# A change to a kernel

A Trainium2 kernel in raw Bass. Each change is traced through the code before it is run; then its result is given, and at the end why.

## The inputs

From the reference program:

~~~python
kernel_name = 'mk_conv_attn_hybrid_d2_conv_nchw128_r4_2dc75a'
~~~

The reference program's inputs, by name, type and shape:

~~~text
x: float32 [4, 32, 16, 16]
L0_conv_W_fc: float32 [32, 32]
L0_conv_b_fc: float32 [32]
L0_conv_gamma: float32 [32]
L0_conv_beta: float32 [32]
L1_ffn_sigma: float32 [16]
L1_ffn_phi: float32 [1024, 16]
L1_ffn_M_u: float32 [4, 3, 32, 32]
L1_ffn_M_phi_plus: float32 [4, 16, 32, 32]
L1_ffn_M_phi_minus: float32 [4, 16, 32, 32]
L1_ffn_log_weights: float32 [4]
L1_ffn_gumbel: float32 [4]
~~~

## The kernel

This version passes the check below.

~~~python
from contextlib import ExitStack
import numpy as np
import concourse.bass as bass
from concourse import mybir
ALU = mybir.AluOpType
ACT = mybir.ActivationFunctionType
F32 = mybir.dt.float32
F16 = mybir.dt.float16
I32 = mybir.dt.int32
AX_X = mybir.AxisListType.X
B, C, T = 4, 32, 256
P = B * C
HT = T // 2
NX = 4
K = 16
NTAU = 3
PH = P // C
PA = P // C
NM = T // PH
NS = NM // PA
NG = 4
EG = C // NG
PAD = PH
BN_EPS = 1e-5
GN_EPS = 1e-5
LN_EPS = 1e-5
RADIUS2 = 16.0 ** 2
USCALE = 256.0
PTOP = 2.0 ** 15
TINY = 1e-15
IDENT, CENTER, SAME_C, REP_K = (n * P for n in range(4))
SIGN = 4 * P
COL32 = SIGN + 2
BMASK = COL32 + B
NCONST = BMASK + B * 6
P_BIAS, P_GAMMA, P_BETA, P_SIGMA, P_LOGW, P_GUMBEL = 0, 1, 2, 3, 4, 4 + NX
P_EXPERT = P_GUMBEL + NX
P_RANK = P_EXPERT + NX
P_LENS = P_RANK + NX
P_WT = P_LENS + NX
NSMALL = P_WT + P
WARM_START, WARM_SILU, WARM_STD, WARM_Z, WARM_XM, WARM_LAST = 10, 2, 2, 1, 1, 1
def stu_hybrid_kernel(nc, x, consts, small, mfilt, phi, mu, out):
    with ExitStack() as ctx:
        def sb(name, shape, dt=F32):
            return ctx.enter_context(nc.sbuf_tensor(name, shape, dt))
        sems = {}
        def sem(name):
            if name not in sems:
                sems[name] = ctx.enter_context(nc.semaphore("s_" + name))
            return sems[name]
        bank = [ctx.enter_context(nc.psum_tensor(f"bank{i}", [P, 512], F32)) for i in range(4)]
        quad = ctx.enter_context(nc.psum_tensor("quad", [P, 4, 512], F32))
        chainA, chainB, gbank = bank[0], bank[1], (bank[2][:, :], bank[3][:, :])
        x_sb = sb("x_sb", [P, T])
        cst = sb("cst", [P, NCONST])
        ident16 = sb("ident16", [P, P], F16)
        sml = sb("sml", [P, NSMALL])
        m_sb = sb("m_sb", [P, C * C])
        junk = sb("junk", [P, C * C])
        phi_sb = sb("phi_sb", [P, T])
        phis = sb("phis", [P, T])
        mu_sb = sb("mu_sb", [P, NX, C])
        mumix = sb("mumix", [P, NX, C])
        mtap = sb("mtap", [P, C])
        neghalf = sb("neghalf", [P, P], F16)
        maskhalf = sb("maskhalf", [P, B], F16)
        hq = sb("hq", [P, 2, T], F16)
        ones32 = sb("ones32", [P, P])
        busy = sb("busy", [P, 1], F16)
        spare = sb("spare", [P, 8])
        tpos = sb("tpos", [P, T])
        maskp = sb("maskp", [P, T])
        eps = sb("eps", [P, 4])
        lg = sb("lg", [P, 6 * NX])
        tiny = sb("tiny", [P, 32])
        wsum = sb("wsum", [P, 2, NX])
        rw = sb("rw", [P, P])
        mst = sb("mst", [P, C, C])
        gh = sb("gh", [P, NS, C, PA], F16)
        gl = sb("gl", [P, NS, C, PA], F16)
        g0 = sb("g0", [P, C])
        st = sb("st", [P, 8])
        h = sb("h", [P, T])
        hsq = sb("hsq", [P, T])
        thr = sb("thr", [P, 2, B])
        hb = sb("hb", [P, T])
        hgraph = sb("hgraph", [P, B, 2, T])
        deg = sb("deg", [P, 2, B])
        rdeg = sb("rdeg", [P, 2, B])
        rdegc = sb("rdegc", [P, T])
        xe = sb("xe", [P, 2, P])
        edgec = sb("edgec", [P, T])
        edget = sb("edget", [P, 2, B, C])
        conv = sb("conv", [P, T])
        cm = sb("cm", [P, T])
        bnst = sb("bnst", [P, B, 6])
        y = sb("y", [P, T])
        th = sb("th", [P, T])
        silu = sb("silu", [P, T])
        x1 = sb("x1", [P, T])
        wo = sb("wo", [P, T])
        xm = sb("xm", [P, T])
        sq = sb("sq", [P, T])
        std = sb("std", [P, 8])
        rstd = sb("rstd", [P, 8])
        rden = sb("rden", [P, 2, B])
        z = sb("z", [P, T])
        zt = sb("zt", [P, 2, B, C])
        e_sb = sb("e_sb", [P, B, 2, T])
        den = sb("den", [P, 2, B])
        o_sb = sb("o_sb", [P, T])
        t2 = sb("t2", [P, T])
        u32 = sb("u32", [P, T])
        u2 = sb("u2", [P, 2, PAD + T], F16)
        v2 = sb("v2", [P, 2, B, T], F16)
        yb = sb("yb", [P, B, T])
        res = sb("res", [P, T])
        ident = cst[:, IDENT:IDENT + P]
        logits, expl, soft, ranked, wts, onehot = (lg[:, n * NX:(n + 1) * NX] for n in range(6))
        (lmax, lsum, smax, ws, sig, sc_m, isc, p2_m, phimax, lrec, bnd, fmax, rowm, mul1, q1, bp, wsc, scm,
         length) = (tiny[:, n:n + 1] for n in range(19))
        mean, var, gstd, grstd = (st[:, n:n + 1] for n in range(4))
        bnaff = sb("bnaff", [P, 7])
        bvar, brstd, ba2, gamma2, beta2 = (bnaff[:, n + 2:n + 3] for n in range(5))
        power = sb("power", [P, 1])
        rs6 = sb("rs6", [P, 6])
        cs6 = sb("cs6", [P, 6])
        block = ctx.enter_context(nc.Block())
        mixbank = (gbank[0], chainB[:, :])
        edgebank = chainB[:, 0:T].rearrange("p (h b c) -> p h b c", h=2, b=B)
        gacc = tuple(acc.rearrange("p (s e a) -> p s e a", e=EG, a=PA)
                     for acc in (gbank[0], gbank[1], chainB[:, :], gbank[0]))
        backbank = (chainB, chainA)
        @block.sync
        def _(sp):
            sp.dma_start(x_sb[:, :], x).then_inc(sem("x_in"), 16)
            sp.dma_start(phi_sb[:, :], phi).then_inc(sem("phi_in"), 16)
            sp.dma_start(m_sb[:, :], mfilt).then_inc(sem("m_in"), 16)
            sp.dma_start(cst[:, :], consts).then_inc(sem("const_in"), 16)
            sp.dma_start(mu_sb[:, :, :], mu.rearrange("p (i f) -> p i f", i=NX)).then_inc(sem("mu_in"), 16)
            for half in range(2):
                t = slice(HT * half, HT * half + HT)
                sp.wait_ge(sem("res"), half + 1)
                sp.dma_start(out[:, t], res[:, t]).then_inc(sem("out"), 16)
            sp.wait_ge(sem("out"), 32)
        @block.gpsimd
        def _(pool):
            step = [0]
            def link(ins):
                step[0] += 1
                ins.then_inc(sem("pool_step"), 1)
                pool.wait_ge(sem("pool_step"), step[0])
            pool.memset(neghalf[:, :], -0.5).then_inc(sem("half"), 1)
            link(pool.memset(maskhalf[:, :], 0.0))
            for b in range(B):
                pool.memset(maskhalf[32 * b:32 * b + 32, b:b + 1], -0.5).then_inc(sem("half"), 1)
            pool.wait_ge(sem("half"), 1 + B)
            pool.memset(u2[:, :, 0:PAD], 0.0).then_inc(sem("zero"), 1)
            pool.memset(ones32[:, :], 1.0).then_inc(sem("ones"), 1)
            pool.iota(tpos[:, :], [[1, T]], base=0, channel_multiplier=0,
                      allow_small_or_imprecise_dtypes=True).then_inc(sem("tpos"), 1)
            pool.memset(power[:, :], -0.5).then_inc(sem("power"), 1)
            pool.wait_ge(sem("small_in"), 16)
            pool.wait_ge(sem("h"), 1)
            pool.tensor_scalar(hb[:, :], h[:, :], sml[:, P_BIAS:P_BIAS + 1], 0.0, ALU.add, ALU.add)\
                .then_inc(sem("hb"), 1)
            pool.wait_ge(sem("phi_in"), 16)
            pool.wait_ge(sem("const_in"), 16)
            pool.tensor_tensor(phis[:, :].rearrange("p (m s) -> p m s", s=2),
                               phi_sb[:, :].rearrange("p (m s) -> p m s", s=2),
                               cst[:, SIGN:SIGN + 2].unsqueeze(1).broadcast_to([P, HT, 2]), ALU.mult)\
                .then_inc(sem("phis"), 1)
            pool.wait_ge(sem("mu_in"), 16)
            pool.wait_ge(sem("wts"), 1)
            link(pool.tensor_tensor(mumix[:, :, :], mu_sb[:, :, :], wts.unsqueeze(2).broadcast_to([P, NX, C]),
                                    ALU.mult))
            link(pool.tensor_tensor(mumix[:, 0:2, :], mumix[:, 0:2, :], mumix[:, 2:4, :], ALU.add))
            link(pool.tensor_tensor(mtap[:, :], mumix[:, 0, :], mumix[:, 1, :], ALU.add))
            pool.wait_ge(sem("bn_var"), 1)
            pool.wait_ge(sem("power"), 1)
            pool.tensor_tensor(brstd, bvar, power[:, :], ALU.pow).then_inc(sem("bn_rstd"), 1)
            pool.wait_ge(sem("scale_m"), 2)
            link(pool.tensor_scalar(mtap[:, :], mtap[:, :], scm, 0.0, ALU.mult, ALU.add))
            pool.wait_ge(sem("tpos"), 1)
            pool.wait_ge(sem("length"), 1)
            pool.tensor_scalar(maskp[:, :], tpos[:, :], length, isc, ALU.is_lt, ALU.mult).then_inc(sem("mask"), 1)
            for q in range(NG):
                pool.wait_ge(sem(f"g_low{q}"), 1)
            link(pool.tensor_tensor(g0[:, :], gh[:, 0, :, 0], gl[:, 0, :, 0], ALU.add))
            link(pool.tensor_tensor(g0[:, :], g0[:, :], mtap[:, :], ALU.add))
            link(pool.tensor_scalar(gh[:, 0, :, 0], g0[:, :], 1.0, 0.0, ALU.mult, ALU.add))
            pool.tensor_tensor(gl[:, 0, :, 0], g0[:, :], gh[:, 0, :, 0], ALU.subtract).then_inc(sem("g_ready"), 1)
        @block.scalar
        def _(act):
            act.dma_start(sml[:, 0:P_WT], small[:, 0:P_WT]).then_inc(sem("small_in"), 16)
            act.dma_start(sml[:, P_WT:NSMALL], small[:, P_WT:NSMALL]).then_inc(sem("weight_in"), 16)
            loads = []
            def tables(func):
                loads.append(func)
                act.activation(spare[:, len(loads) - 1:len(loads)], eps[:, 0:1], func)
            def g_high(q):
                act.wait_ge(sem(f"g_psum{q}"), PH)
                act.activation(gh[:, :, EG * q:EG * q + EG, :], gacc[q], ACT.Copy).then_inc(sem(f"g_high{q}"), 1)
            act.wait_ge(sem("eps"), 1)
            tables(ACT.Sqrt)
            act.wait_ge(sem("gn_mv"), 1)
            act.activation(gstd, var, ACT.Sqrt, bias=eps[:, 0:1]).then_inc(sem("gn_std"), 1)
            act.wait_ge(sem("h"), 1)
            act.activation(hq[:, 0, :], h[:, :], ACT.Square).then_inc(sem("hsq_high"), 1)
            act.activation(hsq[:, :], h[:, :], ACT.Square).then_inc(sem("hsq"), 1)
            act.wait_ge(sem("small_in"), 16)
            act.activation(sig, sml[:, P_SIGMA:P_SIGMA + 1], ACT.Sqrt).then_inc(sem("sig"), 1)
            act.wait_ge(sem("sig"), 1)
            act.activation(sig, sig, ACT.Sqrt).then_inc(sem("sig"), 1)
            act.wait_ge(sem("logits"), 1)
            act.activation(expl, ranked, ACT.Exp, accum_out=lsum).then_inc(sem("expl"), 1)
            act.wait_ge(sem("xe_psum"), 1)
            act.activation(xe[:, :, :], gbank[1][:, 0:2 * P].rearrange("p (h f) -> p h f", h=2), ACT.Copy)\
               .then_inc(sem("xe"), 1)
            act.wait_ge(sem("m_in"), 16)
            act.activation(junk[:, :], m_sb[:, :], ACT.Abs, accum_out=rowm).then_inc(sem("rowm"), 1)
            def edge_rows(b):
                r = slice(32 * b, 32 * b + 32)
                act.wait_ge(sem("edge_psum"), b + 1)
                act.activation(edgec[r, :], chainA[r, 0:T], ACT.Copy).then_inc(sem("edgec"), 1)
            edge_rows(0)
            act.wait_ge(sem("mu_in"), 16)
            act.wait_ge(sem("rowm"), 1)
            act.activation(junk[:, 0:NX * C], mu_sb[:, :, :].rearrange("p i f -> p (i f)"), ACT.Abs, accum_out=mul1)\
               .then_inc(sem("rowm"), 1)
            edge_rows(1)
            act.wait_ge(sem("const_in"), 16)
            act.activation(ident16[:, :], ident, ACT.Copy).then_inc(sem("ident16"), 1)
            edge_rows(2)
            edge_rows(3)
            act.wait_ge(sem("rdegc_psum"), B)
            act.activation(rdegc[:, :], gbank[1][:, 0:T], ACT.Copy).then_inc(sem("rdegc"), 1)
            for n in range(2):
                act.wait_ge(sem("mix_psum"), n + 1)
                act.activation(mst[:, 16 * n:16 * n + 16, :], mixbank[n].rearrange("p (e d) -> p e d", d=C),
                               ACT.Copy).then_inc(sem("mst"), 1)
            act.wait_ge(sem("halves"), 1)
            act.wait_ge(sem("cm"), 1)
            act.activation(th[:, :], cm[:, :], ACT.Tanh, scale=ba2, bias=beta2).then_inc(sem("th"), 1)
            tables(ACT.Sqrt)
            act.wait_ge(sem("xm_psum"), 1)
            act.activation(sq[:, :], quad[:, 0, 0:T], ACT.Square).then_inc(sem("sq"), 1)
            act.wait_ge(sem("var_psum"), 1)
            act.activation(std[:, :], chainA[:, T:T + 2 * B], ACT.Sqrt, bias=eps[:, 2:3]).then_inc(sem("std"), 1)
            tables(ACT.Exp)
            g_high(0)
            g_high(1)
            for n in range(2):
                for b in range(B):
                    act.wait_ge(sem(f"scores{b}"), 2)
                    act.activation(e_sb[:, b, n, :], quad[:, b, n * T:(n + 1) * T], ACT.Exp,
                                   accum_out=den[:, n, b:b + 1]).then_inc(sem("exp"), 1)
            tables(ACT.Sqrt)
            act.wait_ge(sem("av"), B)
            act.activation(o_sb[:, :], chainA[:, 0:T], ACT.Copy).then_inc(sem("o"), 1)
            act.wait_ge(sem("xm_psum"), 2)
            act.activation(sq[:, :], quad[:, 0, 0:T], ACT.Square).then_inc(sem("sq"), 1)
            act.wait_ge(sem("var_psum"), 2)
            act.activation(std[:, :], chainA[:, T:T + 2 * B], ACT.Sqrt, bias=eps[:, 3:4], scale=USCALE ** -2)\
               .then_inc(sem("std"), 1)
            for b in range(2):
                act.wait_ge(sem(f"v_psum{b}"), PH)
            for half in range(2):
                t = slice(HT * half, HT * half + HT)
                act.activation(v2[:, 0, 0:2, t], quad[:, 0:2, t], ACT.Copy).then_inc(sem("v_act"), 1)
            for b in range(2):
                act.wait_ge(sem(f"v_psum{b}"), 2 * PH)
            act.activation(v2[:, 1, 0:2, :], quad[:, 0, :].rearrange("p (b t) -> p b t", b=2), ACT.Copy)\
               .then_inc(sem("v_act"), 1)
        @block.tensor
        def _(pe):
            def keep_busy(dst, count):
                for _ in range(count):
                    pe.matmul(dst, busy[:, 0:1].broadcast_to([P, P]), busy[:, 0:1].broadcast_to([P, 512]),
                              start=True, stop=True)
            def turn(dst, src, signal):
                for n in range(2):
                    mm = pe.transpose(dst[:, n * P:(n + 1) * P], src[:, n * P:(n + 1) * P], ident)
                mm.then_inc(sem(signal), 1)
            def turn_rows(dst, rows, signal, halves=(0, 1)):
                for n in halves:
                    for b in range(B):
                        mm = pe.matmul(dst[32 * b:32 * b + 32, n * P:(n + 1) * P],
                                       rows[:, n * B + b:n * B + b + 1].broadcast_to([P, C]), ident,
                                       start=True, stop=True)
                        if n == halves[-1]:
                            mm.then_inc(sem(signal), 1)
            def taps(pair):
                for e in range(EG):
                    for n in pair:
                        r = slice(32 * n, 32 * n + 32)
                        for q in range(PH):
                            mm = pe.matmul(gacc[n][32 * q:32 * q + 32, :, e, :],
                                           mst[r, EG * n + e, :], phis[r, q:T:PH], start=True, stop=True)
                            if e == EG - 1:
                                mm.then_inc(sem(f"g_psum{n}"), 1)
            def mix(n):
                pe.matmul(mixbank[n], rw[:, :], m_sb[:, 512 * n:512 * n + 512], start=True, stop=True)\
                  .then_inc(sem("mix_psum"), 1)
            pe.wait_ge(sem("busy"), 1)
            keep_busy(gbank[1], WARM_START)
            pe.wait_ge(sem("h"), 1)
            for b in range(B):
                r = slice(32 * b, 32 * b + 32)
                for n in range(2):
                    pe.matmul(quad[:, b, n * T:(n + 1) * T], h[r, n * HT:(n + 1) * HT], h[r, :],
                              start=(n == 0), stop=False, skip_group_check=True)
            pe.wait_ge(sem("half"), 1 + B)
            pe.wait_ge(sem("hsq_high"), 1)
            pe.wait_ge(sem("hsq_low"), 1)
            for n in range(2):
                for part in range(2):
                    mm = pe.matmul(gbank[0][:, n * B:(n + 1) * B], hq[:, part, n * HT:(n + 1) * HT],
                                   maskhalf[:, :], start=(part == 0), stop=(part == 1))
            mm.then_inc(sem("sqi_psum"), 1)
            for b in range(B):
                r = slice(32 * b, 32 * b + 32)
                for part in range(2):
                    mm = pe.matmul(quad[:, b, :], neghalf[r, :],
                                   hq[r, part, :].unsqueeze(1).broadcast_to([32, 2, T]),
                                   start=False, stop=(part == 1), skip_group_check=True)
                mm.then_inc(sem(f"gram{b}"), 1)
            pe.wait_ge(sem("weight_in"), 16)
            for n in range(2):
                mm = pe.matmul(gbank[1][:, n * P:(n + 1) * P], h[:, n * HT:(n + 1) * HT], sml[:, P_WT:P_WT + P],
                               start=True, stop=True)
            mm.then_inc(sem("xe_psum"), 1)
            def edge_sums(b, n):
                pe.wait_ge(sem("compare"), 2 * b + n + 1)
                mm = pe.matmul(chainA[32 * b:32 * b + 32, 0:T], xe[:, n, 32 * b:32 * b + 32], hgraph[:, b, n, :],
                               start=(n == 0), stop=(n == 1))
                if n == 1:
                    mm.then_inc(sem("edge_psum"), 1)
            def turn_edges(b, dst):
                r = slice(32 * b, 32 * b + 32)
                pe.wait_ge(sem("edgec"), b + 1)
                if b:
                    pe.wait_ge(sem("edget_psum"), b)
                for n in range(2):
                    mm = pe.matmul(dst[:, n, :], edgec[r, n * P:(n + 1) * P],
                                   cst[r, IDENT + 32 * b:IDENT + 32 * b + 32], start=True, stop=True)
                mm.then_inc(sem("edget_psum"), 1)
            pe.wait_ge(sem("xe"), 1)
            pe.wait_ge(sem("const_in"), 16)
            edge_sums(0, 0)
            edge_sums(0, 1)
            edge_sums(1, 0)
            for b in range(1, B):
                edge_sums(b, 1)
                turn_edges(b - 1, edgebank[:, :, b - 1, :])
                if b < B - 1:
                    edge_sums(b + 1, 0)
            pe.wait_ge(sem("rdeg"), 1)
            turn_rows(gbank[1], rdeg[:, :, :].rearrange("p h b -> p (h b)"), "rdegc_psum")
            turn_edges(B - 1, quad[:, 1, 0:2 * C].rearrange("p (h c) -> p h c", h=2))
            pe.wait_ge(sem("ones"), 1)
            pe.wait_ge(sem("bp"), 1)
            pe.matmul(gbank[0][:, 2 * B:2 * B + 1], ones32[:, :], bp, start=True, stop=True)\
              .then_inc(sem("bound_psum"), 1)
            pe.wait_ge(sem("edget"), 2)
            for n in range(2):
                for b in range(B):
                    mm = pe.matmul(quad[32 * b:32 * b + 32, 0, 0:T], edget[:, n, b, :], hgraph[:, b, n, :],
                                   start=(n == 0), stop=(n == 1))
                    if n == 1:
                        mm.then_inc(sem("vert_psum"), 1)
            pe.wait_ge(sem("m_in"), 16)
            pe.wait_ge(sem("rw"), 1)
            mix(0)
            mix(1)
            pe.wait_ge(sem("bnst"), 1)
            pe.matmul(chainA[:, 0:B * 6], cst[:, SAME_C:SAME_C + P], bnst[:, :, :].rearrange("p b s -> p (b s)"),
                      start=True, stop=True).then_inc(sem("bn_psum"), 1)
            pe.wait_ge(sem("phis"), 1)
            pe.wait_ge(sem("mst"), 1)
            pe.wait_ge(sem("rdegc"), 1)
            taps((0, 1))
            pe.wait_ge(sem("vert"), 1)
            pe.matmul(quad[:, 0, 0:T], cst[:, CENTER:CENTER + P], x_sb[:, :], start=True, stop=False)
            keep_busy(quad[:, 2, :], WARM_SILU)
            pe.wait_ge(sem("silu"), 1)
            pe.matmul(quad[:, 0, 0:T], cst[:, CENTER:CENTER + P], silu[:, :], start=False, stop=True)\
              .then_inc(sem("xm_psum"), 1)
            def variance(n_th):
                pe.wait_ge(sem("sq"), n_th)
                for n in range(2):
                    mm = pe.matmul(chainA[:, T + n * B:T + (n + 1) * B], sq[:, n * P:(n + 1) * P],
                                   cst[:, COL32:COL32 + B], start=True, stop=True)
                mm.then_inc(sem("var_psum"), 1)
            keep_busy(quad[:, 2, :], WARM_XM)
            variance(1)
            keep_busy(quad[:, 2, :], WARM_STD)
            pe.wait_ge(sem("rstd"), 1)
            turn_rows(chainA, rstd, "rstdc_psum")
            keep_busy(quad[:, 2, :], WARM_Z)
            pe.wait_ge(sem("z"), 1)
            for b in range(B):
                r = slice(32 * b, 32 * b + 32)
                for n in range(2):
                    pe.matmul(quad[:, b, n * T:(n + 1) * T], z[r, n * HT:(n + 1) * HT], z[r, :],
                              start=True, stop=True).then_inc(sem(f"scores{b}"), 1)
            turn(chainA[:, T:2 * T], z, "zt_psum")
            pe.wait_ge(sem("mst"), 2)
            pe.wait_ge(sem("g_low0"), 1)
            taps((2, 3))
            pe.wait_ge(sem("zt"), 1)
            for n in range(2):
                for b in range(B):
                    pe.wait_ge(sem("exp"), n * B + b + 1)
                    mm = pe.matmul(chainA[32 * b:32 * b + 32, 0:T], zt[:, n, b, :], e_sb[:, b, n, :],
                                   start=(n == 0), stop=(n == 1))
                    if n == 1:
                        mm.then_inc(sem("av"), 1)
                if n == 0:
                    pe.wait_ge(sem("g_low1"), 1)
                    keep_busy(gbank[1], WARM_LAST)
                    pe.wait_ge(sem("rden"), 1)
                    turn_rows(gbank[1], rden[:, :, :].rearrange("p h b -> p (h b)"), "rden_psum0", (0,))
            pe.wait_ge(sem("rden"), 2)
            turn_rows(gbank[1], rden[:, :, :].rearrange("p h b -> p (h b)"), "rden_psum1", (1,))
            pe.wait_ge(sem("x1"), 1)
            pe.matmul(quad[:, 0, 0:T], cst[:, CENTER:CENTER + P], x1[:, :], start=True, stop=False)
            pe.wait_ge(sem("wo"), 1)
            pe.matmul(quad[:, 0, 0:T], cst[:, CENTER:CENTER + P], wo[:, :], start=False, stop=True)\
              .then_inc(sem("xm_psum"), 1)
            keep_busy(quad[:, 2, :], WARM_XM)
            variance(2)
            keep_busy(quad[:, 2, :], WARM_STD)
            pe.wait_ge(sem("rstd"), 2)
            turn_rows(chainA, rstd, "rstdc_psum")
            keep_busy(quad[:, 2, :], WARM_Z)
            def to_phases(part, b, dst):
                for q in range(PH):
                    pe.matmul(dst[32 * q:32 * q + 32, :], ident16[:, 32 * b:32 * b + 32],
                              u2[:, part, PAD - q:PAD - q + T], start=True, stop=True).then_inc(sem(f"v_psum{b}"), 1)
            def convolve(half, g, part, steps, first=False, last=False):
                acc = gbank[half].rearrange("p (b t) -> p b t", b=B)
                for s in steps:
                    begin = HT * half - PH * PA * s
                    lag = max(0, -begin)
                    mm = pe.matmul(acc[:, :, lag:HT], g[:, s, :, :].rearrange("p e a -> p (e a)"),
                                   v2[:, part, :, begin + lag:begin + HT],
                                   start=(first and s == steps[0]), stop=(last and s == steps[-1]),
                                   skip_group_check=True)
                if last:
                    mm.then_inc(sem("stu_psum"), 1)
            def steps(half, zero_last=False):
                order = list(range(NS // 2 * (half + 1)))
                return order[1:] + order[:1] if zero_last else order
            pe.wait_ge(sem("ident16"), 1)
            pe.wait_ge(sem("zero"), 1)
            pe.wait_ge(sem("xm"), 2)
            pe.wait_ge(sem("u_high"), 1)
            for b in range(B):
                to_phases(0, b, quad[:, b, 0:T])
            for q in range(NG):
                pe.wait_ge(sem(f"g_low{q}"), 1)
            pe.wait_ge(sem("v_act"), 1)
            pe.wait_ge(sem("v_dve"), 1)
            convolve(0, gl, 0, steps(0, True)[:-1], first=True)
            pe.wait_ge(sem("v_act"), 2)
            pe.wait_ge(sem("v_dve"), 2)
            convolve(1, gl, 0, steps(1, True)[:-1], first=True)
            pe.wait_ge(sem("g_ready"), 1)
            convolve(0, gl, 0, (0,))
            convolve(1, gl, 0, (0,))
            pe.wait_ge(sem("u_low"), 1)
            for b in range(B):
                to_phases(1, b, quad[:, b // 2, (b % 2) * T:(b % 2) * T + T])
            convolve(0, gh, 0, steps(0))
            convolve(1, gh, 0, steps(1))
            pe.wait_ge(sem("v_act"), 3)
            pe.wait_ge(sem("v_dve"), 3)
            convolve(0, gh, 1, steps(0), last=True)
            convolve(1, gh, 1, steps(1), last=True)
            for half in range(2):
                pe.wait_ge(sem("stu"), half + 1)
                for a in range(PA):
                    begin = max(HT * half, PH * a)
                    for b in range(B):
                        mm = pe.matmul(backbank[half][32 * b:32 * b + 32, begin:HT * half + HT],
                                       cst[:, IDENT + a:IDENT + P:PA],
                                       yb[:, b, begin - PH * a:HT * half + HT - PH * a],
                                       start=(a == 0), stop=(a == PA - 1), skip_group_check=True)
                        if a == PA - 1:
                            mm.then_inc(sem(f"back{half}"), 1)
        @block.vector
        def _(dve):
            step = [0]
            def mark(ins):
                step[0] += 1
                ins.then_inc(sem("dve_step"), 1)
            def settle():
                dve.wait_ge(sem("dve_step"), step[0])
            def link(ins):
                mark(ins)
                settle()
            def g_high(q):
                dve.wait_ge(sem(f"g_psum{q}"), PH)
                dve.tensor_copy(gh[:, :, EG * q:EG * q + EG, :], gacc[q])\
                   .then_inc(sem(f"g_high{q}"), 1)
            def g_low(q):
                part = slice(EG * q, EG * q + EG)
                dve.wait_ge(sem(f"g_high{q}"), 1)
                dve.tensor_tensor(gl[:, :, part, :], gacc[q], gh[:, :, part, :], ALU.subtract)\
                   .then_inc(sem(f"g_low{q}"), 1)
            dve.memset(busy[:, :], 1.0).then_inc(sem("busy"), 1)
            for n, v in enumerate((GN_EPS, BN_EPS, LN_EPS, LN_EPS * USCALE ** -2)):
                ins = dve.memset(eps[:, n:n + 1], v)
            ins.then_inc(sem("eps"), 1)
            dve.wait_ge(sem("x_in"), 16)
            link(dve.bn_stats(rs6[:, :], x_sb[:, :]))
            dve.bn_aggr(st[:, 0:2], rs6[:, :]).then_inc(sem("gn_mv"), 1)
            dve.wait_ge(sem("small_in"), 16)
            mark(dve.tensor_tensor(logits, sml[:, P_LOGW:P_LOGW + NX], sml[:, P_GUMBEL:P_GUMBEL + NX], ALU.add))
            dve.wait_ge(sem("gn_std"), 1)
            mark(dve.reciprocal(grstd, gstd))
            settle()
            dve.tensor_scalar(h[:, :], x_sb[:, :], mean, grstd, ALU.subtract, ALU.mult).then_inc(sem("h"), 1)
            mark(dve.reduce_max(lmax, logits, AX_X))
            dve.wait_ge(sem("h"), 1)
            settle()
            dve.tensor_scalar(ranked, logits, lmax, None, ALU.subtract).then_inc(sem("logits"), 1)
            dve.wait_ge(sem("hsq"), 1)
            dve.wait_ge(sem("hsq_high"), 1)
            dve.tensor_tensor(hq[:, 1, :], hsq[:, :], hq[:, 0, :], ALU.subtract).then_inc(sem("hsq_low"), 1)
            dve.wait_ge(sem("phi_in"), 16)
            mark(dve.tensor_reduce(phimax, phi_sb[:, :], AX_X, ALU.max, apply_absolute_value=True))
            dve.wait_ge(sem("sqi_psum"), 1)
            dve.tensor_scalar(thr[:, :, :].rearrange("p h b -> p (h b)"), gbank[0][:, 0:2 * B], -1.0, -RADIUS2 / 2,
                              ALU.mult, ALU.add).then_inc(sem("thr"), 1)
            def compare(b, n):
                dve.wait_ge(sem(f"gram{b}"), 1)
                dve.tensor_scalar(hgraph[:, b, n, :], quad[:, b, n * T:(n + 1) * T], thr[:, n, b:b + 1],
                                  0.0, ALU.is_gt, ALU.add, accum_out=deg[:, n, b:b + 1]).then_inc(sem("compare"), 1)
            def edges_scaled(first, last, turned):
                dve.tensor_tensor(edget[:, :, first:last, :], turned,
                                  rdeg[:, :, first:last].unsqueeze(3).broadcast_to([P, 2, last - first, C]), ALU.mult)\
                   .then_inc(sem("edget"), 1)
            dve.wait_ge(sem("thr"), 1)
            compare(0, 0)
            dve.wait_ge(sem("expl"), 1)
            mark(dve.reciprocal(lrec, lsum))
            compare(0, 1)
            settle()
            mark(dve.tensor_scalar(soft, expl, lrec, None, ALU.mult))
            compare(1, 0)
            settle()
            mark(dve.reduce_max(smax, soft, AX_X))
            compare(1, 1)
            settle()
            mark(dve.scalar_tensor_tensor(out=ranked, in0=soft, scalar=smax, in1=sml[:, P_RANK:P_RANK + NX],
                                          op0=ALU.is_equal, op1=ALU.mult))
            compare(2, 0)
            settle()
            mark(dve.reduce_max(fmax, ranked, AX_X))
            compare(2, 1)
            settle()
            mark(dve.scalar_tensor_tensor(out=wts, in0=ranked, scalar=fmax, in1=soft,
                                          op0=ALU.is_equal, op1=ALU.subtract))
            compare(3, 0)
            settle()
            dve.tensor_tensor(wts, wts, soft, ALU.add).then_inc(sem("wts"), 1)
            compare(3, 1)
            dve.wait_ge(sem("wts"), 1)
            dve.wait_ge(sem("sig"), 2)
            mark(dve.scalar_tensor_tensor(out=wsum[:, 0, :], in0=wts, scalar=sig, in1=sml[:, P_EXPERT:P_EXPERT + NX],
                                          op0=ALU.mult, op1=ALU.mult, accum_out=ws))
            dve.wait_ge(sem("compare"), 2 * B)
            dve.reciprocal(rdeg[:, :, :], deg[:, :, :]).then_inc(sem("rdeg"), 1)
            settle()
            mark(dve.tensor_tensor(q1, ws, phimax, ALU.mult))
            dve.wait_ge(sem("rdeg"), 1)
            dve.wait_ge(sem("edget_psum"), B - 1)
            edges_scaled(0, B - 1, edgebank[:, :, 0:B - 1, :])
            settle()
            dve.wait_ge(sem("rowm"), 2)
            dve.scalar_tensor_tensor(out=bp, in0=rowm, scalar=q1, in1=mul1, op0=ALU.mult, op1=ALU.add)\
               .then_inc(sem("bp"), 1)
            mark(dve.tensor_scalar(onehot, ranked, fmax, None, ALU.is_equal))
            mark(dve.tensor_scalar(gamma2, sml[:, P_GAMMA:P_GAMMA + 1], 0.5, None, ALU.mult))
            mark(dve.tensor_scalar(beta2, sml[:, P_BETA:P_BETA + 1], 0.5, None, ALU.mult))
            dve.wait_ge(sem("edget_psum"), B)
            edges_scaled(B - 1, B, quad[:, 1, 0:2 * C].rearrange("p (h b c) -> p h b c", h=2, b=1))
            dve.wait_ge(sem("bound_psum"), 1)
            link(dve.tensor_scalar(bnd, gbank[0][:, 2 * B:2 * B + 1], TINY, None, ALU.max))
            link(dve.tensor_scalar(p2_m.bitcast(I32), bnd.bitcast(I32), 0x7F800000, None, ALU.bitwise_and))
            link(dve.reciprocal(sc_m, p2_m))
            link(dve.scalar_tensor_tensor(out=wsc, in0=sc_m, scalar=PTOP / 2, in1=ws, op0=ALU.mult, op1=ALU.mult))
            dve.wait_ge(sem("const_in"), 16)
            dve.tensor_scalar(rw[:, :], cst[:, REP_K:REP_K + P], wsc, None, ALU.mult).then_inc(sem("rw"), 1)
            dve.wait_ge(sem("vert_psum"), B)
            dve.wait_ge(sem("rdegc"), 1)
            dve.tensor_tensor(conv[:, :], quad[:, 0, 0:T], rdegc[:, :], ALU.mult).then_inc(sem("vert"), 1)
            dve.wait_ge(sem("vert"), 1)
            dve.wait_ge(sem("hb"), 1)
            link(dve.tensor_tensor(conv[:, :], conv[:, :], hb[:, :], ALU.add))
            link(dve.bn_stats(cs6[:, :], conv[:, :]))
            dve.tensor_tensor(bnst[:, :, :], cst[:, BMASK:BMASK + B * 6].rearrange("p (b s) -> p b s", b=B),
                              cs6[:, :].unsqueeze(1).broadcast_to([P, B, 6]), ALU.mult).then_inc(sem("bnst"), 1)
            dve.scalar_tensor_tensor(out=wsum[:, 1, :], in0=onehot, scalar=1.0, in1=sml[:, P_LENS:P_LENS + NX],
                                     op0=ALU.mult, op1=ALU.mult, accum_out=length).then_inc(sem("length"), 1)
            dve.wait_ge(sem("bn_psum"), 1)
            dve.bn_aggr(bnaff[:, 0:2], chainA[:, 0:B * 6]).then_inc(sem("bn_mv"), 1)
            dve.wait_ge(sem("bn_mv"), 1)
            dve.tensor_scalar(bvar, bnaff[:, 1:2], BN_EPS, None, ALU.add).then_inc(sem("bn_var"), 1)
            dve.tensor_scalar(cm[:, :], conv[:, :], bnaff[:, 0:1], None, ALU.subtract).then_inc(sem("cm"), 1)
            dve.wait_ge(sem("bn_rstd"), 1)
            settle()
            dve.tensor_tensor(ba2, brstd, gamma2, ALU.mult).then_inc(sem("halves"), 1)
            dve.wait_ge(sem("halves"), 1)
            dve.wait_ge(sem("cm"), 1)
            dve.tensor_scalar(y[:, :], cm[:, :], ba2, beta2, ALU.mult, ALU.add).then_inc(sem("y"), 1)
            dve.tensor_scalar(isc, p2_m, 2.0 / PTOP / USCALE, None, ALU.mult).then_inc(sem("scale_m"), 1)
            dve.tensor_scalar(scm, sc_m, PTOP / 2, None, ALU.mult).then_inc(sem("scale_m"), 1)
            dve.wait_ge(sem("y"), 1)
            dve.wait_ge(sem("th"), 1)
            dve.scalar_tensor_tensor(out=silu[:, :], in0=th[:, :], scalar=1.0, in1=y[:, :],
                                     op0=ALU.add, op1=ALU.mult).then_inc(sem("silu"), 1)
            dve.wait_ge(sem("silu"), 1)
            dve.tensor_tensor(x1[:, :], silu[:, :], x_sb[:, :], ALU.add).then_inc(sem("x1"), 1)
            dve.wait_ge(sem("sq"), 1)
            dve.tensor_copy(xm[:, :], quad[:, 0, 0:T]).then_inc(sem("xm"), 1)
            dve.wait_ge(sem("std"), 1)
            dve.reciprocal(rstd[:, :], std[:, :]).then_inc(sem("rstd"), 1)
            dve.wait_ge(sem("xm"), 1)
            dve.wait_ge(sem("rstdc_psum"), B)
            dve.tensor_tensor(z[:, :], xm[:, :], chainA[:, 0:T], ALU.mult).then_inc(sem("z"), 1)
            g_low(0)
            dve.wait_ge(sem("zt_psum"), 1)
            dve.tensor_copy(zt[:, :, :, :].rearrange("p h b c -> p (h b c)"), chainA[:, T:2 * T]).then_inc(sem("zt"), 1)
            g_low(1)
            dve.wait_ge(sem("exp"), B)
            dve.reciprocal(rden[:, 0, :], den[:, 0, :]).then_inc(sem("rden"), 1)
            g_high(2)
            dve.wait_ge(sem("exp"), 2 * B)
            dve.reciprocal(rden[:, 1, :], den[:, 1, :]).then_inc(sem("rden"), 1)
            g_low(2)
            dve.wait_ge(sem("o"), 1)
            dve.wait_ge(sem("rden_psum0"), B)
            dve.wait_ge(sem("rden_psum1"), B)
            dve.tensor_tensor(wo[:, :], gbank[1][:, 0:T], o_sb[:, :], ALU.mult).then_inc(sem("wo"), 1)
            dve.wait_ge(sem("wo"), 1)
            dve.tensor_tensor(t2[:, :], wo[:, :], x1[:, :], ALU.add).then_inc(sem("t2"), 1)
            g_high(3)
            dve.wait_ge(sem("sq"), 2)
            dve.tensor_copy(xm[:, :], quad[:, 0, 0:T]).then_inc(sem("xm"), 1)
            dve.wait_ge(sem("std"), 2)
            dve.reciprocal(rstd[:, :], std[:, :]).then_inc(sem("rstd"), 1)
            g_low(3)
            dve.wait_ge(sem("xm"), 2)
            dve.wait_ge(sem("rstdc_psum"), 2 * B)
            uh, ul = (u2[:, n, PAD:PAD + T] for n in range(2))
            dve.tensor_tensor(uh, xm[:, :], chainA[:, 0:T], ALU.mult).then_inc(sem("u_high"), 1)
            mark(dve.tensor_tensor(u32[:, :], xm[:, :], chainA[:, 0:T], ALU.mult))
            for b in (2, 3):
                dve.wait_ge(sem(f"v_psum{b}"), PH)
            for half in range(2):
                t = slice(HT * half, HT * half + HT)
                dve.tensor_copy(v2[:, 0, 2:4, t], quad[:, 2:4, t]).then_inc(sem("v_dve"), 1)
            settle()
            dve.wait_ge(sem("u_high"), 1)
            dve.tensor_tensor(ul, u32[:, :], uh, ALU.subtract).then_inc(sem("u_low"), 1)
            for b in (2, 3):
                dve.wait_ge(sem(f"v_psum{b}"), 2 * PH)
            dve.tensor_copy(v2[:, 1, 2:4, :], quad[:, 1, :].rearrange("p (b t) -> p b t", b=2))\
               .then_inc(sem("v_dve"), 1)
            dve.wait_ge(sem("mask"), 1)
            for half in range(2):
                t = slice(HT * half, HT * half + HT)
                dve.wait_ge(sem("stu_psum"), half + 1)
                dve.tensor_tensor(yb[:, :, t], gbank[half].rearrange("p (b t) -> p b t", b=B),
                                  maskp[:, t].unsqueeze(1).broadcast_to([P, B, HT]), ALU.mult).then_inc(sem("stu"), 1)
            dve.wait_ge(sem("t2"), 1)
            for half in range(2):
                t = slice(HT * half, HT * half + HT)
                dve.wait_ge(sem(f"back{half}"), B)
                dve.tensor_tensor(res[:, t], backbank[half][:, t], t2[:, t], ALU.add).then_inc(sem("res"), 1)
def constants():
    p = np.arange(P)
    group, chan = p // C, p % C
    same_group = group[:, None] == group[None, :]
    same_chan = chan[:, None] == chan[None, :]
    k = p % K
    minus = (p // K) % 2
    c = np.zeros((P, NCONST))
    c[:, IDENT:IDENT + P] = np.eye(P)
    c[:, CENTER:CENTER + P] = (same_chan - 1.0 / C) * same_group
    c[:, SAME_C:SAME_C + P] = same_chan
    c[:, REP_K:REP_K + P] = (k[:, None] == k[None, :]) & (minus[:, None] == minus[None, :])
    c[:, SIGN] = 1.0
    c[:, SIGN + 1] = 1.0 - 2.0 * minus
    c[:, COL32:COL32 + B] = (group[:, None] == np.arange(B)) / C
    c[:, BMASK:BMASK + B * 6] = np.repeat(group[:, None] == np.arange(B), 6, axis=1)
    return c.astype(np.float32)
def kernel(x, L0_conv_W_fc, L0_conv_b_fc, L0_conv_gamma, L0_conv_beta, L1_ffn_sigma, L1_ffn_phi, L1_ffn_M_u,
           L1_ffn_M_phi_plus, L1_ffn_M_phi_minus, L1_ffn_log_weights, L1_ffn_gumbel):
    import concourse.bacc as bacc
    from concourse.bass_utils import run_bass_kernel_spmd
    as_np = np.asarray
    small = np.zeros((P, NSMALL), np.float32)
    for b in range(B):
        small[32 * b:32 * b + 32, P_WT + 32 * b:P_WT + 32 * b + 32] = as_np(L0_conv_W_fc).T
    small[:, P_BIAS] = np.tile(as_np(L0_conv_b_fc), B)
    small[:, P_GAMMA] = np.tile(as_np(L0_conv_gamma), B)
    small[:, P_BETA] = np.tile(as_np(L0_conv_beta), B)
    small[:, P_SIGMA] = np.tile(as_np(L1_ffn_sigma), P // K)
    small[:, P_LOGW:P_LOGW + NX] = as_np(L1_ffn_log_weights)
    small[:, P_GUMBEL:P_GUMBEL + NX] = as_np(L1_ffn_gumbel)
    small[:, P_EXPERT:P_EXPERT + NX] = np.repeat(np.eye(NX), P // NX, axis=0)
    small[:, P_RANK:P_RANK + NX] = np.arange(NX, 0, -1)
    small[:, P_LENS:P_LENS + NX] = (T >> np.arange(NX))[None, :] - PH * (np.arange(P) % PA)[:, None]
    mfilt = np.stack([as_np(L1_ffn_M_phi_plus), as_np(L1_ffn_M_phi_minus)], 1).transpose(0, 1, 2, 4, 3)
    phi4 = np.tile(as_np(L1_ffn_phi)[:T].T, (P // K, 1))
    mu = as_np(L1_ffn_M_u)
    mu4 = np.zeros((PH, C, NX, C), np.float32)
    mu4[:NTAU] = mu.transpose(1, 2, 0, 3)
    ins = {
        "in_x": np.ascontiguousarray(as_np(x)).reshape(P, T),
        "in_consts": constants(),
        "in_small": small,
        "in_mfilt": np.ascontiguousarray(mfilt).reshape(P, C * C),
        "in_phi": np.ascontiguousarray(phi4),
        "in_mu": mu4.reshape(P, NX * C),
    }
    nc = bacc.Bacc("TRN2", target_bir_lowering=False, num_devices=1)
    aps = [nc.dram_tensor(n, a.shape, mybir.dt.from_np(a.dtype), kind="ExternalInput").ap() for n, a in ins.items()]
    out = nc.dram_tensor("out", (P, T), F32, kind="ExternalOutput").ap()
    stu_hybrid_kernel(nc, *aps, out)
    r = run_bass_kernel_spmd(nc, [ins], core_ids=[0])
    return r.results[0]["out"].reshape(B, C, 16, 16)
~~~

## The check

Each version is built for the chip and then run in the instruction-level simulator with its race detector on. The run must end, and the outputs must be finite and agree with the reference within bounds. A version can fail by a data race, a semaphore race, a deadlock, NaN or inf, wrong values, a read of memory that it has not written, or a refusal by the build. The simulator fills memory that was never written with NaN and refuses most reads of bytes that still belong to an earlier tile. The race detector takes semaphore waits and drains, with what follows from them, as order. Queue order serves between TensorE's matmuls and transposes, except in the row-tile case below; on another engine it does not order a compute instruction's write after an earlier compute instruction's read, whatever the distance. It also counts as data races, when nothing orders them, two engines on one PSUM bank and 32-partition quadrant, reads included; two matmuls from different row tiles of one tiling mode into one bank and quadrant; and two Pool instructions in which different Q7 cores both read or both write the same 16 partitions, the cores being counted from each operand's start partition. A wait on an engine's compute instruction covers its earlier compute instructions. Most reads of SBUF or PSUM bytes last written under another tensor's name are refused, padding included.

## Change 1, to the kernel above

~~~diff
--- before.py
+++ after.py
@@ -39,7 +39,7 @@
 P_LENS = P_RANK + NX
 P_WT = P_LENS + NX
 NSMALL = P_WT + P
-WARM_START, WARM_SILU, WARM_STD, WARM_Z, WARM_XM, WARM_LAST = 10, 2, 2, 1, 1, 1
+WARM_START, WARM_SILU, WARM_STD, WARM_Z, WARM_XM = 10, 2, 2, 1, 1
 def stu_hybrid_kernel(nc, x, consts, small, mfilt, phi, mu, out):
     with ExitStack() as ctx:
         def sb(name, shape, dt=F32):
@@ -253,12 +253,12 @@
             g_high(1)
             for n in range(2):
                 for b in range(B):
-                    act.wait_ge(sem(f"scores{b}"), 2)
+                    act.wait_ge(sem(f"scores{b}"), n + 1)
                     act.activation(e_sb[:, b, n, :], quad[:, b, n * T:(n + 1) * T], ACT.Exp,
                                    accum_out=den[:, n, b:b + 1]).then_inc(sem("exp"), 1)
-            tables(ACT.Sqrt)
             act.wait_ge(sem("av"), B)
             act.activation(o_sb[:, :], chainA[:, 0:T], ACT.Copy).then_inc(sem("o"), 1)
+            tables(ACT.Sqrt)
             act.wait_ge(sem("xm_psum"), 2)
             act.activation(sq[:, :], quad[:, 0, 0:T], ACT.Square).then_inc(sem("sq"), 1)
             act.wait_ge(sem("var_psum"), 2)
@@ -400,9 +400,9 @@
             turn_rows(chainA, rstd, "rstdc_psum")
             keep_busy(quad[:, 2, :], WARM_Z)
             pe.wait_ge(sem("z"), 1)
-            for b in range(B):
-                r = slice(32 * b, 32 * b + 32)
-                for n in range(2):
+            for n in range(2):
+                for b in range(B):
+                    r = slice(32 * b, 32 * b + 32)
                     pe.matmul(quad[:, b, n * T:(n + 1) * T], z[r, n * HT:(n + 1) * HT], z[r, :],
                               start=True, stop=True).then_inc(sem(f"scores{b}"), 1)
             turn(chainA[:, T:2 * T], z, "zt_psum")
@@ -419,7 +419,6 @@
                         mm.then_inc(sem("av"), 1)
                 if n == 0:
                     pe.wait_ge(sem("g_low1"), 1)
-                    keep_busy(gbank[1], WARM_LAST)
                     pe.wait_ge(sem("rden"), 1)
                     turn_rows(gbank[1], rden[:, :, :].rearrange("p h b -> p (h b)"), "rden_psum0", (0,))
             pe.wait_ge(sem("rden"), 2)
~~~

### Trace

1. Hunks in order.
 - Constants: `WARM_LAST` is dropped from the tuple.
 - ScalarE Exp loop: the wait on `scores{b}` goes from 2 to `n + 1`. It touches `quad` banks b, `e_sb`, `den` and semaphore `exp`.
 - ScalarE: `tables(ACT.Sqrt)` moves below the `o_sb` copy. It touches one column of `spare`.
 - TensorE scores: loop order goes from b-outer to n-outer. It touches `quad` banks 0 to 3 and `scores0` to `scores3`.
 - TensorE AV section: `keep_busy(gbank[1], WARM_LAST)` is removed.

2. Constants. Five names now meet five values, 10, 2, 2, 1, 1. The only use of `WARM_LAST` was the removed `keep_busy` line, so no name is left undefined. Closed.

3. Removed warm-up matmul. Does a later read need its bytes or its order? It wrote all 512 columns of `gbank[1]`. The next reader of that bank is `wo`, reading `gbank[1][:, 0:T]`. `turn_rows(..., "rden_psum0", (0,))` writes columns 0–127 and `(1,)` writes 128–255, over four 32-partition blocks each, all with `start=True`. Every byte read is therefore written. The preceding `pe.wait_ge(sem("g_low1"), 1)` stays, so the VectorE read of `gacc[1]` in `g_low(1)` still precedes the first write; ScalarE's `g_high(1)` read precedes `g_low(1)` through `g_high1`. Closed by the retained wait.

4. Moved table load. `loads` has the same sequence Sqrt, Sqrt, Exp, Sqrt, so the fourth call still writes `spare[:, 3:4]` from `eps[:, 0:1]`, set long before under `eps`. Only the Copy into `o_sb` now precedes it. No wait moves relative to the Copy: `av >= B` still guards `chainA[:, 0:T]`. Closed.

5. Semaphore counts of the new scores order. TensorE now issues (n=0: b=0,1,2,3), then (n=1: b=0,1,2,3). Each matmul increments its own `scores{b}`, so `scores0` goes to 1 at matmul 1 and to 2 at matmul 5. The ScalarE wait for n=0 is 1, met by the n=0 matmul. For n=1 it is 2, met by the n=1 matmul. Both increments of one semaphore come from TensorE, whose matmuls complete in program order as the Trainium skill's TensorE page states. No wait can be met by the wrong increment, and the data of the half being read is present. Deadlock is also absent: these matmuls wait on nothing but `z`.

6. Do the two halves share a bank? `quad` is `[P, 4, 512]` F32, so index b is 512 × 4 = 2048 bytes, one whole bank per partition. `quad[:, b, 0:T]` is bytes 0–1023 and `quad[:, b, T:2T]` is bytes 1024–2047 of the same bank. The output spans 128 partitions, so all four quadrants are touched by both halves.

7. Is ScalarE's n=0 read ordered against TensorE's n=1 write of that bank? Take b=0. The reader is `act.activation(e_sb[:, 0, 0, :], quad[:, 0, 0:T], ACT.Exp, ...)` after `scores0 >= 1`. The writer is `pe.matmul(quad[:, 0, T:2T], ...)`, fifth in the loop. TensorE has no wait between matmul 1 and matmul 5, and the first `exp` wait on TensorE comes after `turn`, `taps((2, 3))` and `zt`. So the write does not wait for the read. In the other direction the read waits only for 1, which does not cover matmul 5.

8. Could ScalarE's earlier work supply the order? `g_high(0)` and `g_high(1)` wait on `g_psum0` and `g_psum1`, which come from `taps((0, 1))`, issued before the scores. `tables(ACT.Exp)` waits on nothing. None covers an n=1 scores matmul. The same gap exists for b=1 (matmul 6), b=2 (matmul 7) and b=3 (matmul 8). The earlier value 2 required both halves of the bank to be complete; the new value no longer does. The PSUM page of the Trainium skill says a TensorE write and a ScalarE read on one bank and quadrant collide even at disjoint columns, so the disjoint columns do not help.

9. Row tiles. Contraction rows are `z[r, ...]`, 32 partitions at 32b, so matmuls of different b are different row tiles. Each b writes only bank b, and both n of one bank come from the same row tile. No conflict between the TensorE writes arises from the reorder.

10. Weighing. The values would be right on a lucky schedule, and the semaphores and waits terminate. The fault is the unordered pair of steps 7 and 8: the Exp read of the first half of bank b and the scores matmul writing the second half. It is absent of order on every schedule and is the only fault found. The forecast is a data race by PSUM bank conflict.

Verdict before the run: it fails with a data race (chance of passing: 4 in 100).

### Result

The version failed with a data race.

~~~text
PsumBankConflict: PSUM bank conflict (core 0): Activation READ(quad) and the earlier PE WRITE(quad) both use PSUM bank 4, partitions 0-31, and nothing orders them: the earlier instruction is PE instruction #155 and engine Activation is only synchronized with PE instructions through #151.
Prior Instruction I-387 :  PE Matmult out=[dt.float32@quad_set+256:[[2048, 128], [1, 256]]] in=[dt.float32@z_set:[[256, 32], [1, 256]], dt.float32@z_set+128:[[256, 32], [1, 128]]] start_tensor_calc=True stop_tensor_calc=True tile_size=(32, 128) tile_position=(0, 0)  update:S[s_scores0]++1
Current Instruction I-164 : ACT Activation wait:S[s_scores0]>=1 out=[dt.float32@e_sb_set:[[2048, 128], [1, 256]], dt.float32@den_set:[[8, 128], [1, 1]]] in=[dt.float32@quad_set:[[2048, 128], [1, 256]], 0, 1, 0] func=ActivationFunctionType.Exp  update:S[s_exp]++1
~~~

## Trying a fix

Step 7 found it: PE #155 (I-387) is matmul 5, writing `quad[:, 0, T:2T]` in bank 4; I-164 waits only for `s_scores0` at 1, covering PE through #151, matmul 1. Each second-half write needs to wait for its bank's first Exp; waiting there keeps the early Exp.

~~~diff
--- before.py
+++ after.py
@@ -404,4 +404,6 @@
                 for b in range(B):
                     r = slice(32 * b, 32 * b + 32)
+                    if n:
+                        pe.wait_ge(sem("exp"), b + 1)
                     pe.matmul(quad[:, b, n * T:(n + 1) * T], z[r, n * HT:(n + 1) * HT], z[r, :],
                               start=True, stop=True).then_inc(sem(f"scores{b}"), 1)
~~~

The Exp of half 0 in bank b raises `exp` to b + 1, so the second matmul of that bank follows the read, and the half 1 Exp follows that matmul through `scores{b}` at 2. Deadlock is the new risk: the first four Exps need only the first four scores and `taps((0, 1))`, issued earlier, so no cycle closes. Later `exp` increments come in order from ScalarE. A hidden second fault seems unlikely. Chance of passing: 94 in 100.

The patched version passed the check.

The run confirms that the order is complete under this check, without deadlock; the patched version was not run on a chip. The patch cures the fault: each wait names its own bank's first Exp. It keeps the early Exp; the second scores, and `turn` and `taps((2, 3))` behind them, now wait for those Exps. "Needs to wait" is too strong: raising the ScalarE wait to 2 would also order the pair.

## Why change 1 failed

The PSUM page of the Trainium skill and the check decide the case: two engines must not touch one bank and quadrant unordered, even at disjoint columns. Before the change the Exp's wait for 2 on `scores{b}` protected these lines. A chip would be at risk too: that page measured TensorE writes against ScalarE reads raising `PSUM_COLLISION` with wrong data read. Overlap of this pair on a chip was not run.

The trace in hindsight. Step 7 decided it, and step 6 supplied the shared bank; both hold. The patched version keeps the removal of `keep_busy(gbank[1], WARM_LAST)`, the moved `tables(ACT.Sqrt)`, the n-outer scores and the wait for `n + 1`, so steps 2, 3 and 4 agree with the passing run. No second fault showed.

To carry over. When a change lets an instruction start earlier on part of a PSUM bank, check whether another engine may read or write that bank in the same quadrant with nothing ordering the two; disjoint columns give no protection.
